# A change to a kernel

A Trainium2 kernel in Tile. Each change is traced through the code before it is run; then its result is given, and at the end why.

## The inputs

From the reference program:

~~~python
kernel_name = 'mk_gnn_resnorm_d1_gnn_r8_b32963'
def setup_inputs(seed: int=0):
    np.random.seed(seed)
    _w = jnp.asarray
    def _rec_inputs():
        import jax
        import jax.numpy as jnp
        _gk = jax.random.key(seed)
        x = -0.000202 + 1 * jax.random.normal(jax.random.fold_in(_gk, 1), (6250, 128), jnp.float32)
        src = jax.random.randint(jax.random.fold_in(_gk, 2), (100000,), 0, 6250, jnp.int32)
        dst = jax.random.randint(jax.random.fold_in(_gk, 3), (100000,), 0, 6250, jnp.int32)
        _o = jnp.argsort(dst, stable=True)
        src = src[_o]
        dst = dst[_o]
        edge_attr_4 = 0.000714719 + 1.00021 * jax.random.normal(jax.random.fold_in(_gk, 11), (100000, 4), jnp.float32)
        return (x, src, dst, edge_attr_4)
    x, src, dst, edge_attr_4 = _rec_inputs()
    def _L0_gnn_setup():
        import jax, jax.numpy as jnp
        import numpy as np
        N = 6250
        E = 100000
        H = 128
        ED = 4
        def layer_norm(x, g, b, eps=1e-05):
            mu = jnp.mean(x, axis=-1, keepdims=True)
            var = jnp.mean(jnp.square(x - mu), axis=-1, keepdims=True)
            return (x - mu) * jax.lax.rsqrt(var + eps) * g + b
        key = jax.random.key(seed)
        ks = jax.random.split(key, 12)
        def lin(k, fan_in, fan_out):
            bound = 1.0 / np.sqrt(fan_in)
            kw, kb = jax.random.split(k)
            W = jax.random.uniform(kw, (fan_in, fan_out), minval=-bound, maxval=bound, dtype=jnp.float32)
            b = jax.random.uniform(kb, (fan_out,), minval=-bound, maxval=bound, dtype=jnp.float32)
            return (W, b)
        node_features = jax.random.normal(ks[0], (N, H), dtype=jnp.float32)
        edge_index = jax.random.randint(ks[1], (2, E), 0, N, dtype=jnp.int32)
        edge_features = jax.random.normal(ks[2], (E, ED), dtype=jnp.float32)
        mW1, mb1 = lin(ks[3], 2 * H + ED, H)
        mW2, mb2 = lin(ks[4], H, H)
        uW1, ub1 = lin(ks[5], 2 * H, H)
        uW2, ub2 = lin(ks[6], H, H)
        ln_g = jnp.ones((H,), dtype=jnp.float32)
        ln_b = jnp.zeros((H,), dtype=jnp.float32)
        return {'node_features': node_features, 'edge_features': edge_features, 'mW1': mW1, 'mb1': mb1, 'mW2': mW2, 'mb2': mb2, 'uW1': uW1, 'ub1': ub1, 'uW2': uW2, 'ub2': ub2, 'ln_g': ln_g, 'ln_b': ln_b, 'edge_index': edge_index}
    _L0_gnn_all = _L0_gnn_setup()
    _L0_gnn_in = {k: v for k, v in _L0_gnn_all.items() if k in ('mW1', 'mb1', 'mW2', 'mb2', 'uW1', 'ub1', 'uW2', 'ub2', 'ln_g', 'ln_b')}
    del _L0_gnn_all
    return {'x': x, 'src': src, 'dst': dst, 'edge_attr_4': edge_attr_4, 'L0_gnn_mW1': _L0_gnn_in['mW1'], 'L0_gnn_mb1': _L0_gnn_in['mb1'], 'L0_gnn_mW2': _L0_gnn_in['mW2'], 'L0_gnn_mb2': _L0_gnn_in['mb2'], 'L0_gnn_uW1': _L0_gnn_in['uW1'], 'L0_gnn_ub1': _L0_gnn_in['ub1'], 'L0_gnn_uW2': _L0_gnn_in['uW2'], 'L0_gnn_ub2': _L0_gnn_in['ub2'], 'L0_gnn_ln_g': _L0_gnn_in['ln_g'], 'L0_gnn_ln_b': _L0_gnn_in['ln_b']}
~~~

## The kernel

This version passes the check below.

~~~python
from contextlib import ExitStack
import concourse.bass as bass
import concourse.tile as tile
from concourse import mybir
from concourse.masks import make_identity
from concourse._compat import with_exitstack
F32 = mybir.dt.float32
I32 = mybir.dt.int32
U8 = mybir.dt.uint8
AF = mybir.ActivationFunctionType
OP = mybir.AluOpType
AX = mybir.AxisListType
ENG = mybir.EngineType
PSUM = bass.MemoryType.PSUM
DRAM = bass.MemoryType.DRAM
P = 128
EPS = 1e-5
IN_RANGE = "indices of nodes, which the reference takes to be in range"
@with_exitstack
def kernel_body(
    ctx: ExitStack,
    tc: tile.TileContext,
    x: bass.AP,
    src: bass.AP,
    dst: bass.AP,
    edge_attr: bass.AP,
    mW1: bass.AP,
    mb1: bass.AP,
    mW2: bass.AP,
    mb2: bass.AP,
    uW1: bass.AP,
    ub1: bass.AP,
    uW2: bass.AP,
    ub2: bass.AP,
    ln_g: bass.AP,
    ln_b: bass.AP,
    out: bass.AP,
):
    nc = tc.nc
    N, H = x.shape
    E, ED = edge_attr.shape
    assert H == P and mW1.shape[0] == 2 * H + ED
    NT = -(-N // P)
    NP = NT * P
    G = 8
    GE = G * P
    NG = -(-E // GE)
    assert NG <= P
    W = 96
    NW = NP + W
    K1 = W + ED
    RB = 14
    AHEAD = 4
    LEAD = 2
    RAW = 5
    NQ = 4
    NM = 4
    BT = 4
    NC = 10
    EC = E // NC
    EQ = 80
    EJ = EC // EQ
    assert NG % RB == 0 and EC * NC == E and EJ * EQ == EC
    consts = ctx.enter_context(tc.tile_pool(name="consts", bufs=1))
    dram = ctx.enter_context(tc.tile_pool(name="dram", bufs=1, space=DRAM))
    fixed = ctx.enter_context(tc.tile_pool(name="fixed", bufs=1, space=PSUM))
    def groups(n, g):
        return [(i, min(g, n - i)) for i in range(0, n, g)]
    def bcast(name, row):
        t = consts.tile([P, H], F32, name=name)
        nc.sync.dma_start(t, row.rearrange("(o f) -> o f", o=1).to_broadcast([P, H]))
        return t
    batches = []
    for i0, n in groups(NT - 2, BT):
        batches.append((i0, n, (i0 + n) * P * E // (N * GE) + 1))
    batches.append((NT - 2, 2, NG))
    edges = ExitStack()
    edges.enter_context(tc.manual_schedule(engines={ENG.SP}))
    gath = edges.enter_context(tc.tile_pool(name="gath", bufs=AHEAD + 2))
    work = edges.enter_context(tc.tile_pool(name="edge", bufs=2))
    ps = edges.enter_context(tc.tile_pool(name="edge_ps", bufs=2, space=PSUM))
    def wide():
        return ps.tile([P, G, P], F32, name="pre")
    def narrow():
        return ps.tile([P, 2 * P], F32, name="pt")
    tables = ExitStack()
    tpool = tables.enter_context(tc.tile_pool(name="tables", bufs=1, side="right"))
    def by_group(a, pad):
        t = tpool.tile([P, GE], I32, name="list", bufs=2)
        full, rest = divmod(E, GE)
        low = full // 32 * 32
        if rest:
            nc.vector.memset(t[low:NG], pad)
        nc.sync.dma_start(t[:low], a[: low * GE].rearrange("(p j) -> p j", j=GE))
        for k in range(low, full):
            nc.sync.dma_start(t[k : k + 1], a[k * GE : (k + 1) * GE].rearrange("(o j) -> o j", o=1))
        if rest:
            nc.sync.dma_start(
                t[full : full + 1, :rest], a[full * GE :].rearrange("(o j) -> o j", o=1)
            )
        return t[:NG]
    def by_lane_now(g):
        t = consts.tile([P, G], I32, name=f"src{g}")
        nc.sync.dma_start(t, src[g * GE : (g + 1) * GE].rearrange("(i p) -> p i", p=P))
        return t
    src_0 = by_lane_now(0)
    x_sb = tpool.tile([P, NT, H], F32, name="x_sb")
    nf = N // P
    w1 = consts.tile([P, 2, H], F32, name="w1")
    src_l = by_group(src, 0)
    nc.scalar.dma_start(w1, mW1[: 2 * H].rearrange("(s k) f -> k s f", k=P))
    if N % P:
        nc.vector.memset(x_sb[:, nf, :], 0.0)
    for k, (i0, n) in enumerate(groups(nf, G)):
        eng = nc.sync if k % 2 else nc.scalar
        eng.dma_start(
            x_sb[:, i0 : i0 + n, :], x[i0 * P : (i0 + n) * P].rearrange("(i p) c -> p i c", p=P)
        )
    if N % P:
        nc.sync.dma_start(x_sb[: N - nf * P, nf, :], x[nf * P :])
    dst_l = by_group(dst, N)
    b1 = bcast("b1", mb1)
    mv = []
    for k in range(NM):
        t = consts.tile([K1, H], F32, name=f"mv{k}")
        nc.sync.dma_start(t[W:], mW1[2 * H :])
        mv.append(t)
    ident = consts.tile([P, P], F32, name="ident")
    make_identity(nc, ident)
    w_row_i = consts.tile([P, W], I32, name="w_row_i")
    nc.gpsimd.iota(w_row_i, pattern=[[1, W]], base=0, channel_multiplier=0)
    held_ps = fixed.tile([P, W + H], F32, name="held_ps")
    w_row, b_b = held_ps[:, :W], held_ps[:, W:]
    nc.vector.tensor_copy(w_row, w_row_i)
    p_col_i = consts.tile([P, 1], I32, name="p_col_i")
    nc.gpsimd.iota(p_col_i, pattern=[[0, 1]], base=0, channel_multiplier=1)
    p_col = consts.tile([P, 1], F32, name="p_col")
    nc.vector.tensor_copy(p_col, p_col_i)
    p_next = consts.tile([W, 1], F32, name="p_next")
    nc.vector.tensor_scalar(p_next, p_col[:W], 1.0, None, op0=OP.add)
    ones = consts.tile([P, P], F32, name="ones")
    nc.vector.memset(ones, 1.0)
    eps = consts.tile([P, 1], F32, name="eps")
    nc.vector.memset(eps, EPS)
    acc = consts.tile([P, NW], F32, name="acc")
    deg = consts.tile([1, NW], F32, name="deg")
    deg_g = consts.tile([W, NG], F32, name="deg_g")
    src_i = consts.tile([P, NG, G], I32, name="src_i")
    rel = consts.tile([P, NG, G], F32, name="rel")
    base_p = consts.tile([P, NG], F32, name="base_p")
    base_i = consts.tile([1, NG], I32, name="base_i")
    bad_i = consts.tile([1, 1], I32, name="bad_i")
    def by_lane(to, of):
        pt = wide()
        for i in range(G):
            nc.tensor.transpose(pt[:, i, :NG], of[:, i * P : (i + 1) * P], ident[:NG, :NG])
        nc.vector.tensor_copy(to.rearrange("c g i -> c i g"), pt[:, :, :NG])
    def to_row(col, n):
        pt = narrow()
        nc.tensor.transpose(pt[0:1, :n], col, ident[:n, :n])
        return pt[0:1, :n]
    src_n = work.tile([P, GE], F32, name="s")[:NG]
    nc.vector.tensor_copy(src_n, src_l)
    by_lane(src_i, src_n)
    def destination_lists():
        base_c = work.tile([NG, 1], F32, name="base_c", bufs=1)
        nc.vector.tensor_copy(base_c, dst_l[:, 0:1])
        rel_n = work.tile([P, GE], F32, name="s")[:NG]
        nc.vector.tensor_scalar(rel_n, dst_l, base_c, None, op0=OP.subtract)
        near_n = work.tile([P, GE], F32, name="s")[:NG]
        nc.vector.tensor_scalar(near_n, rel_n, float(W), -1.0, op0=OP.min, op1=OP.max)
        near_u = tpool.tile([NG, GE], U8, name="near_u")
        nc.vector.tensor_scalar(near_u, near_n, 1.0, None, op0=OP.add)
        nc.sync.dma_start(near_d[:, :], near_u)
        by_lane(rel, rel_n)
        base_f = work.tile([1, NG], F32, name="base_f", bufs=1)
        row = to_row(base_c, NG)
        nc.vector.tensor_copy(base_f, row)
        nc.vector.tensor_copy(base_i, row)
        p_b = narrow()
        nc.tensor.matmul(p_b[:, :NG], ones[0:1, :], base_f, start=True, stop=True)
        nc.vector.tensor_scalar(base_p, p_b[:, :NG], p_col, None, op0=OP.add)
        far = work.tile([NG, 2], F32, name="far", bufs=1)
        nc.vector.tensor_reduce(far[:, 0:1], rel_n, AX.X, OP.max)
        nc.vector.tensor_reduce(far[:, 1:2], rel_n, AX.X, OP.min)
        mid = (W - 1) / 2
        nc.vector.tensor_scalar(far, far, -mid, None, op0=OP.add)
        nc.vector.tensor_mul(far, far, far)
        nc.vector.tensor_reduce(far[:, 0:1], far, AX.X, OP.max)
        farthest = work.tile([1, 1], F32, name="farthest", bufs=1)
        nc.vector.tensor_reduce(farthest, to_row(far[:, 0:1], NG), AX.X, OP.max)
        bad = work.tile([1, 2], F32, name="bad", bufs=1)
        nc.vector.tensor_scalar(bad[:, 0:1], farthest, mid * mid, None, op0=OP.is_gt)
        below = work.tile([1, NG], F32, name="below", bufs=1)
        nc.vector.memset(below, 0.0)
        for i0, n, g in batches[:-1]:
            nc.vector.memset(below[:, g:], float((i0 + n) * P))
        nc.vector.tensor_sub(below, below, base_f)
        nc.vector.tensor_reduce(bad[:, 1:2], below, AX.X, OP.max)
        nc.vector.scalar_tensor_tensor(
            bad_i, bad[:, 1:2], 0.0, bad[:, 0:1], op0=OP.is_gt, op1=OP.max
        )
    tab_a = dram.tile([NP, H], F32, name="tab_a")
    tab_b = dram.tile([NW, H], F32, name="tab_b")
    ea_d = dram.tile([ED, NG * GE], F32, name="ea_d")
    near_d = dram.tile([NG, GE], U8, name="near_d")
    rows, bases, near = {}, {}, {}
    def fetch(g):
        if g >= NG:
            return
        rows[g] = gath.tile([P, G, H], F32, name="ga")
        for i in range(G):
            nc.gpsimd.indirect_dma_start(
                out=rows[g][:, i, :],
                out_offset=None,
                in_=x if g < RAW else tab_a[:, :],
                in_offset=bass.IndirectOffsetOnAxis(
                    ap=src_i[:, g, i : i + 1] if g else src_0[:, i : i + 1], axis=0
                ),
            )
    for g in range(RAW):
        fetch(g)
    turn = edges.enter_context(tc.tile_pool(name="turn", bufs=1))
    ea_l = {}
    def attributes(c):
        t = turn.tile([EQ, EJ * ED], F32, name="ea_l")
        chunk = edge_attr[c * EC : (c + 1) * EC]
        nc.sync.dma_start(t, chunk.rearrange("(q j) d -> q (j d)", q=EQ))
        ea_l[c] = t
    def attribute_rows(c):
        t = turn.tile([EQ, ED, EJ], F32, name="ea_t")
        nc.scalar.copy(t, ea_l.pop(c).rearrange("q (j d) -> q d j", d=ED))
        rows = ea_d[:, c * EC : (c + 1) * EC]
        nc.sync.dma_start(rows.rearrange("d (q j) -> q d j", q=EQ), t)
    def destinations(g):
        n = min(NQ, NG - g)
        t = work.tile([W, NQ, GE], U8, name="near")
        flat = near_d[g : g + n].rearrange("(o g) e -> o (g e)", o=1)
        nc.sync.dma_start(
            t[:, :n].rearrange("w g e -> w (g e)"), flat.to_broadcast([W, n * GE])
        )
        for k in range(n):
            near[g + k] = t[:, k, :]
    xT = consts.tile([P, NP], F32, name="xT")
    def by_node(t):
        return t[:NP].rearrange("(i p) f -> p i f", p=P)
    zeros = tpool.tile([W, H], F32, name="zeros")
    nc.vector.memset(zeros, 0.0)
    nc.sync.dma_start(tab_b[NP:NW], zeros)
    def product(i0, n, part):
        pm = wide()
        for i in range(n):
            cols = slice((i0 + i) * P, (i0 + i + 1) * P)
            nc.tensor.matmul(pm[:, i, :], xT[:, cols], w1[:, part, :], start=True, stop=True)
        return pm[:, :n]
    attributes(0)
    for k, (i0, n) in enumerate(groups(NT, G)):
        pt = wide()
        for i in range(n):
            nc.tensor.transpose(pt[:, i, :], x_sb[:, i0 + i, :], ident)
        nc.scalar.copy(xT[:, i0 * P : (i0 + n) * P], pt[:, :n, :].rearrange("p i f -> p (i f)"))
        pm = product(i0, n, 1)
        tb = tpool.tile([P, G, H], F32, name="t", bufs=2)
        nc.vector.tensor_add(tb[:, :n], pm, b1[:, None, :].to_broadcast([P, n, H]))
        nc.sync.dma_start(by_node(tab_b)[:, i0 : i0 + n, :], tb[:, :n])
        if k == 2:
            destination_lists()
            destinations(0)
    attribute_rows(0)
    for i0, n in groups(NT, G):
        pm = product(i0, n, 0)
        ta = tpool.tile([P, G, H], F32, name="t", bufs=2)
        nc.scalar.copy(ta[:, :n], pm)
        nc.sync.dma_start(by_node(tab_a)[:, i0 : i0 + n, :], ta[:, :n])
        cols = slice(i0 * P, NW if i0 + n == NT else (i0 + n) * P)
        nc.vector.memset(acc[:, cols], 0.0)
        nc.vector.memset(deg[:, cols], 0.0)
    if E < NG * GE:
        pad = tpool.tile([ED, NG * GE - E], F32, name="pad")
        nc.vector.memset(pad, 0.0)
        nc.sync.dma_start(ea_d[:, E:], pad)
    tables.close()
    w2u = consts.tile([P, H], F32, name="w2u")
    mb2u = consts.tile([1, H], F32, name="mb2u")
    u1x = consts.tile([P, H], F32, name="u1x")
    u2 = consts.tile([P, H], F32, name="u2")
    ub1_col = consts.tile([P, 1], F32, name="ub1_col")
    ub2_row = consts.tile([1, BT, H], F32, name="ub2_row")
    g_b = consts.tile([P, H], F32, name="g_b")
    raw_w = {}
    def load_weights():
        for name, shape in (("w2", [P, H]), ("u1a", [P, H]), ("mb2", [P, 1]), ("b", [P, H])):
            raw_w[name] = work.tile(shape, F32, name=f"raw_{name}", bufs=1)
        nc.sync.dma_start(raw_w["w2"], mW2)
        nc.sync.dma_start(raw_w["u1a"], uW1[P:])
        nc.sync.dma_start(raw_w["mb2"], mb2.rearrange("(f o) -> f o", o=1))
        nc.sync.dma_start(u1x, uW1[:P])
        nc.sync.dma_start(u2, uW2)
        nc.sync.dma_start(ub1_col, ub1.rearrange("(f o) -> f o", o=1))
        nc.sync.dma_start(
            ub2_row, ub2.rearrange("(o i f) -> o i f", o=1, i=1).to_broadcast([1, BT, H])
        )
        for t, row in ((g_b, ln_g), (raw_w["b"], ln_b)):
            nc.sync.dma_start(t, row.rearrange("(o f) -> o f", o=1).to_broadcast([P, H]))
    def fuse_weights():
        nc.scalar.copy(b_b, raw_w["b"])
        pt = narrow()
        nc.tensor.transpose(pt[:, :P], raw_w["w2"], ident)
        w2T = work.tile([P, P], F32, name="w2T", bufs=1)
        nc.scalar.copy(w2T, pt[:, :P])
        pm = narrow()
        nc.tensor.matmul(pm[:, :H], w2T, raw_w["u1a"], start=True, stop=True)
        nc.tensor.matmul(pm[0:1, H:], raw_w["mb2"], raw_w["u1a"], start=True, stop=True)
        nc.scalar.copy(w2u, pm[:, :H])
        nc.scalar.copy(mb2u, pm[0:1, H:])
    def node_batch(i0, n, work, ps):
        cols = slice(i0 * P, (i0 + n) * P)
        m = (min((i0 + n) * P, N) - i0 * P) // n
        assert m * n == min((i0 + n) * P, N) - i0 * P
        def rows_of(t):
            return t[i0 * P : i0 * P + m * n].rearrange("(p j) f -> p j f", j=n)
        def flat(t):
            return t[:, :n].rearrange("p i f -> p (i f)")
        def moments(v):
            mv = work.tile([P, BT, 2], F32, name="mv")
            for i in range(n):
                st = work.tile([P, 6], F32, name="st")
                nc.vector.bn_stats(st, v[:, i, :])
                nc.vector.bn_aggr(mv[:, i, :], st)
            return mv
        def std(mv):
            r = work.tile([P, BT], F32, name="r")
            nc.scalar.activation(r[:, :n], mv[:, :n, 1], AF.Sqrt, bias=eps)
            return r
        xs = work.tile([P, BT, H], F32, name="xs")
        if m < P:
            nc.vector.memset(xs[m // 32 * 32 :, :n], 0.0)
        nc.sync.dma_start(xs[:m, :n], rows_of(x))
        acc_b = work.tile([P, BT, P], F32, name="acc_b")
        nc.scalar.copy(flat(acc_b), acc[:, cols])
        deg_b = work.tile([1, BT, P], F32, name="deg_b")
        nc.scalar.copy(flat(deg_b), deg[:, cols])
        yield
        y = ps.tile([P, BT, H], F32, name="y")
        nc.tensor.matmul(flat(y), u1x, xT[:, cols], start=True, stop=False)
        nc.tensor.matmul(flat(y), w2u, flat(acc_b), start=False, stop=False)
        nc.tensor.matmul(flat(y), mb2u, flat(deg_b), start=False, stop=True)
        yield
        uT = work.tile([P, BT, P], F32, name="uT")
        nc.scalar.activation(flat(uT), flat(y), AF.Silu, bias=ub1_col)
        nc.tensor.matmul(flat(y), ones[0:1, :], flat(ub2_row), start=True, stop=False)
        by_p = flat(uT).rearrange("k (p j) -> k p j", j=n)
        for i in range(n):
            nc.tensor.matmul(y[:, i, :], by_p[:, :, i], u2, start=False, stop=i == n - 1)
        yield
        nc.vector.tensor_add(y[:, :n], y[:, :n], xs[:, :n])
        mv = moments(y)
        nc.vector.tensor_add(xs[:, :n], xs[:, :n], b_b[:, None, :].to_broadcast([P, n, H]))
        yield
        r = std(mv)
        yield
        nc.vector.reciprocal(r[:, :n], r[:, :n])
        z = work.tile([P, BT, H], F32, name="z")
        for i in range(n):
            nc.vector.scalar_tensor_tensor(
                y[:, i, :], y[:, i, :], mv[:, i, 0:1], g_b, op0=OP.subtract, op1=OP.mult
            )
            nc.vector.scalar_tensor_tensor(
                z[:, i, :], y[:, i, :], r[:, i : i + 1], xs[:, i, :], op0=OP.mult, op1=OP.add
            )
        mz = moments(z)
        yield
        rz = std(mz)
        yield
        nc.vector.reciprocal(rz[:, :n], rz[:, :n])
        shift = work.tile([P, BT], F32, name="shift")
        nc.vector.scalar_tensor_tensor(
            shift[:, :n], mz[:, :n, 0], -1.0, rz[:, :n], op0=OP.mult, op1=OP.mult
        )
        o = work.tile([P, BT, H], F32, name="o")
        for i in range(n):
            nc.scalar.activation(
                o[:, i, :], z[:, i, :], AF.Identity, bias=shift[:, i : i + 1], scale=rz[:, i : i + 1]
            )
        yield
        nc.sync.dma_start(rows_of(out), o[:m, :n])
    def advance(running):
        for b in list(running):
            if next(b, running) is running:
                running.remove(b)
    held = edges.enter_context(tc.tile_pool(name="held", bufs=1))
    NH = 3
    hbuf = []
    for k in range(NH):
        hbuf.append(held.tile([P, G, H], F32, name=f"h{k}"))
    NST = 3
    nodes = edges.enter_context(tc.tile_pool(name="nodes", bufs=1))
    node_ps = edges.enter_context(tc.tile_pool(name="node_ps", bufs=1, space=PSUM))
    stbuf = [held.tile([K1, GE], F32, name=f"st{k}") for k in range(NST)]
    def load_bases(g):
        _, vals = nc.values_load_multi_w_load_instructions(
            base_i[0:1, g : g + RB],
            engines=(ENG.SP, ENG.DVE),
            min_val=0,
            max_val=NP,
            skip_runtime_bounds_check_because=IN_RANGE,
        )
        for k, v in enumerate(vals):
            bases[g + k] = v
    def load(g):
        if g % NQ == 0 and g:
            destinations(g)
        if g % RB == 0:
            load_bases(g)
        nc.sync.dma_start(mv[g % NM][:W], tab_b[bass.ds(bases[g], W), :])
        nc.sync.dma_start(stbuf[g % NST][W:], ea_d[:, g * GE : (g + 1) * GE])
    def matrices(g):
        nc.vector.tensor_scalar(
            stbuf[g % NST][:W],
            near.pop(g),
            p_next,
            0.0,
            op0=OP.is_equal,
            op1=OP.add,
            accum_out=deg_g[:, g : g + 1],
        )
        oh = work.tile([P, G, W], F32, name="oh")
        nc.vector.tensor_tensor(
            oh,
            w_row[:, None, :].to_broadcast([P, G, W]),
            rel[:, g, :, None].to_broadcast([P, G, W]),
            op=OP.is_equal,
        )
        return oh
    def hidden(g):
        h = hbuf[g % NH]
        ga = rows.pop(g)
        raw = g < RAW
        if raw:
            px = wide()
            for i in range(G):
                nc.tensor.transpose(px[:, i, :], ga[:, i, :], ident)
            xg = work.tile([P, G, P], F32, name="s")
            nc.vector.tensor_copy(xg, px)
        pre = wide()
        st = stbuf[g % NST].rearrange("k (i c) -> k i c", i=G)
        for i in range(G):
            nc.tensor.matmul(pre[:, i, :], st[:, i, :], mv[g % NM], start=True, stop=not raw)
            if raw:
                nc.tensor.matmul(pre[:, i, :], xg[:, i, :], w1[:, 0, :], start=False, stop=True)
        if raw:
            nc.scalar.activation(h, pre, AF.Silu)
            return h
        s = work.tile([P, G, H], F32, name="s")
        nc.vector.tensor_add(s, ga, pre)
        nc.scalar.activation(h, s, AF.Silu)
        return h
    def by_nodes(g, h, oh):
        pt = narrow()
        nc.tensor.transpose(pt[0:1, P : P + W], deg_g[:, g : g + 1], ident[:W, :W])
        for i in range(G):
            nc.tensor.matmul(pt[:, :W], h[:, i, :], oh[:, i, :], start=i == 0, stop=i == G - 1)
        return pt
    def add(g, pt):
        for to, of in ((acc, pt[:, :W]), (deg, pt[0:1, P : P + W])):
            at = to[:, bass.ds(bases[g], W)]
            nc.vector.tensor_add(at, at, of)
    for g in range(LEAD):
        load(g)
    oh, h, pt, running = {0: matrices(0)}, {}, {}, []
    for g in range(NG + 2):
        if g == 3:
            load_weights()
        if g == 5:
            fuse_weights()
        for c in range(1, NC):
            if g == max(1, c * EC // GE - 8):
                attributes(c)
            if g == max(1, c * EC // GE - 8) + 1:
                attribute_rows(c)
        if g + AHEAD >= RAW:
            fetch(g + AHEAD)
        if g + LEAD < NG:
            load(g + LEAD)
        if g + 1 < NG:
            oh[g + 1] = matrices(g + 1)
        if g < NG:
            h[g] = hidden(g)
        if 0 <= g - 1 < NG:
            pt[g - 1] = by_nodes(g - 1, h.pop(g - 1), oh.pop(g - 1))
        if g - 2 >= 0:
            add(g - 2, pt.pop(g - 2))
        for i0, n, first in batches:
            if g - 1 == first:
                running.append(node_batch(i0, n, nodes, node_ps))
        advance(running)
    while running:
        advance(running)
    edges.close()
    def all_nodes():
        with tc.tile_pool(name="nodes_g", bufs=2) as nodes:
            with tc.tile_pool(name="nodes_g_ps", bufs=1, space=PSUM) as node_ps:
                for i0, n, _ in batches:
                    running = [node_batch(i0, n, nodes, node_ps)]
                    while running:
                        advance(running)
    bad = nc.values_load(bad_i[0:1, 0:1], min_val=0, max_val=1,
                         skip_runtime_bounds_check_because="the result of a comparison")
    with tc.If(bad > 0):
        general(tc, tab_a, tab_b, src_i, rel, base_p, ea_d, p_col, ident, mW1, acc, deg)
        all_nodes()
def general(tc, tab_a, tab_b, src_i, rel, base_p, ea_d, p_col, ident, mW1, acc, deg):
    nc = tc.nc
    NP, H = tab_a.shape
    _, NG, G = src_i.shape
    ED = ea_d.shape[0]
    GE = G * P
    WR = 144
    SPARE = NP
    NA = NP + P
    with ExitStack() as es:
        dram = es.enter_context(tc.tile_pool(name="g_dram", bufs=1, space=DRAM))
        keep = es.enter_context(tc.tile_pool(name="g_keep", bufs=1))
        ps = es.enter_context(tc.tile_pool(name="g_ps", bufs=1, space=PSUM))
        sums = dram.tile([NA, WR], F32, name="sums")
        zeros = keep.tile([P, WR], F32, name="zeros")
        nc.vector.memset(zeros, 0.0)
        for i in range(NA // P):
            nc.sync.dma_start(sums[i * P : (i + 1) * P], zeros)
        below = keep.tile([P, P], F32, name="below")
        col_i = keep.tile([P, P], I32, name="col_i")
        nc.gpsimd.iota(col_i, pattern=[[1, P]], base=0, channel_multiplier=-1)
        nc.vector.tensor_scalar(below, col_i, 0.0, None, op0=OP.is_lt)
        spare = keep.tile([P, 1], F32, name="spare")
        nc.vector.tensor_scalar(spare, p_col, float(SPARE), None, op0=OP.add)
        we = keep.tile([ED, H], F32, name="we")
        nc.sync.dma_start(we, mW1[2 * H :])
        dst_f = keep.tile([P, NG, G], F32, name="dst_f")
        base_b = keep.tile([P, NG], F32, name="base_b")
        nc.vector.tensor_scalar(base_b, base_p, p_col, None, op0=OP.subtract)
        nc.vector.tensor_tensor(
            dst_f, rel, base_b[:, :, None].to_broadcast([P, NG, G]), op=OP.add
        )
        h = keep.tile([P, G, WR], F32, name="h")
        nc.vector.memset(h[:, :, H:], 0.0)
        nc.vector.memset(h[:, :, H : H + 1], 1.0)
        with tc.For_i(0, NG, 1) as g:
            src_g = keep.tile([P, G], I32, name="src_g")
            nc.vector.tensor_copy(src_g, src_i[:, bass.ds(g, 1), :].rearrange("p g i -> p (g i)"))
            dst_g = keep.tile([P, G], F32, name="dst_g")
            nc.vector.tensor_copy(dst_g, dst_f[:, bass.ds(g, 1), :].rearrange("p g i -> p (g i)"))
            dst_gi = keep.tile([P, G], I32, name="dst_gi")
            nc.vector.tensor_copy(dst_gi, dst_g)
            ea_g = keep.tile([ED, GE], F32, name="ea_g")
            nc.sync.dma_start(ea_g, ea_d[:, bass.ds(g * GE, GE)])
            ga = keep.tile([P, G, H], F32, name="ga")
            gb = keep.tile([P, G, H], F32, name="gb")
            for i in range(G):
                for t, tab, idx in ((ga, tab_a, src_g), (gb, tab_b, dst_gi)):
                    nc.gpsimd.indirect_dma_start(
                        out=t[:, i, :],
                        out_offset=None,
                        in_=tab[:, :],
                        in_offset=bass.IndirectOffsetOnAxis(ap=idx[:, i : i + 1], axis=0),
                    )
            pre = ps.tile([P, G, H], F32, name="pre")
            for i in range(G):
                nc.tensor.matmul(
                    pre[:, i, :], ea_g[:, i * P : (i + 1) * P], we, start=True, stop=True
                )
            s = keep.tile([P, G, H], F32, name="s")
            nc.vector.tensor_add(s, ga, gb)
            nc.vector.tensor_add(s, s, pre)
            nc.scalar.activation(h[:, :, :H], s, AF.Silu)
            for i in range(G):
                d = dst_g[:, i : i + 1]
                pd = ps.tile([P, P], F32, name="pd")
                nc.tensor.transpose(pd, d.to_broadcast([P, P]), ident)
                same = keep.tile([P, P], F32, name="same")
                nc.vector.tensor_tensor(same, pd, d.to_broadcast([P, P]), op=OP.is_equal)
                before = keep.tile([P, P], F32, name="before")
                nc.vector.tensor_mul(before, same, below)
                n_before = keep.tile([P, 1], F32, name="n_before")
                nc.vector.tensor_reduce(n_before, before, AX.X, OP.add)
                shift = keep.tile([P, 1], F32, name="shift")
                nc.vector.tensor_tensor(shift, spare, d, op=OP.subtract)
                nc.vector.scalar_tensor_tensor(
                    shift, n_before, 0.0, shift, op0=OP.is_gt, op1=OP.mult
                )
                row = keep.tile([P, 1], I32, name="row")
                nc.vector.tensor_add(row, shift, d)
                ph = ps.tile([P, WR], F32, name="ph")
                nc.tensor.matmul(ph, same, h[:, i, :], start=True, stop=True)
                hs = keep.tile([P, WR], F32, name="hs")
                nc.vector.tensor_copy(hs, ph)
                nc.gpsimd.indirect_dma_start(
                    out=sums[:, :],
                    out_offset=bass.IndirectOffsetOnAxis(ap=row, axis=0),
                    in_=hs,
                    in_offset=None,
                    compute_op=OP.add,
                )
        for i in range(NP // P):
            part = keep.tile([P, WR], F32, name="part")
            nc.sync.dma_start(part, sums[i * P : (i + 1) * P])
            p_s = ps.tile([P, P], F32, name="p_s")
            nc.tensor.transpose(p_s, part[:, :H], ident)
            nc.vector.tensor_copy(acc[:, i * P : (i + 1) * P], p_s)
            p_d = ps.tile([1, P], F32, name="p_d")
            nc.tensor.transpose(p_d, part[:, H : H + 1], ident)
            nc.vector.tensor_copy(deg[:, i * P : (i + 1) * P], p_d)
_INS = [
    "x", "src", "dst", "edge_attr_4",
    "L0_gnn_mW1", "L0_gnn_mb1", "L0_gnn_mW2", "L0_gnn_mb2",
    "L0_gnn_uW1", "L0_gnn_ub1", "L0_gnn_uW2", "L0_gnn_ub2",
    "L0_gnn_ln_g", "L0_gnn_ln_b",
]
_OUTS = [((6250, 128), "float32")]
def kernel(**inputs):
    import numpy as _np
    import concourse.bacc as _bacc
    import concourse.tile as _tile
    from concourse import mybir as _mybir
    from concourse.bass_utils import run_bass_kernel_spmd as _run
    nc = _bacc.Bacc("TRN2", target_bir_lowering=False, num_devices=1)
    arrays, args = {}, []
    for name in _INS:
        a = _np.ascontiguousarray(inputs[name])
        arrays[f"in_{name}_dram"] = a
        args.append(nc.dram_tensor(f"in_{name}_dram", a.shape, _mybir.dt.from_np(a.dtype), kind="ExternalInput").ap())
    for i, (shape, dtype) in enumerate(_OUTS):
        dt = _mybir.dt.from_np(_np.dtype(dtype))
        args.append(nc.dram_tensor(f"out_{i}_dram", shape, dt, kind="ExternalOutput").ap())
    with _tile.TileContext(nc) as tc:
        kernel_body(tc, *args)
    r = _run(nc, [arrays], core_ids=[0])
    got = tuple(r.results[0][f"out_{i}_dram"] for i in range(len(_OUTS)))
    return got[0]
~~~

## The check

Each version is built for the chip and then run in the instruction-level simulator with its race detector on. The run must end, and the outputs must be finite and agree with the reference within bounds. A version can fail by a data race, a semaphore race, a deadlock, NaN or inf, wrong values, a read of memory that it has not written, or a refusal by the build. The simulator fills memory that was never written with NaN and refuses most reads of bytes that still belong to an earlier tile. Tile gives a tile its slot at its first write; tiles of one tag take their slots in the order in which the code first writes them, while other ready work may be reordered; a deadlock over slots is found when the kernel is built. The race detector takes semaphore waits and drains, with what follows from them, as order. Queue order serves between TensorE's matmuls and transposes, except in the row-tile case below; on another engine it does not order a compute instruction's write after an earlier compute instruction's read, whatever the distance. It also counts as data races, when nothing orders them, two engines on one PSUM bank and 32-partition quadrant, reads included; two matmuls from different row tiles of one tiling mode into one bank and quadrant; and two Pool instructions in which different Q7 cores both read or both write the same 16 partitions, the cores being counted from each operand's start partition. A wait on an engine's compute instruction covers its earlier compute instructions. Most reads of SBUF or PSUM bytes last written under another tensor's name are refused, padding included.

## Change 1, to the kernel above

~~~diff
--- before.py
+++ after.py
@@ -51,10 +51,11 @@
     K1 = W + ED
     RB = 14
     AHEAD = 4
-    LEAD = 2
+    LEAD = 4
     RAW = 5
+    MADE = 3
     NQ = 4
-    NM = 4
+    NM = 5
     BT = 4
     NC = 10
     EC = E // NC
@@ -75,14 +76,14 @@
         batches.append((i0, n, (i0 + n) * P * E // (N * GE) + 1))
     batches.append((NT - 2, 2, NG))
     edges = ExitStack()
-    edges.enter_context(tc.manual_schedule(engines={ENG.SP}))
+    edges.enter_context(tc.manual_schedule(engines={ENG.SP, ENG.PE, ENG.DVE, ENG.Activation}))
     gath = edges.enter_context(tc.tile_pool(name="gath", bufs=AHEAD + 2))
     work = edges.enter_context(tc.tile_pool(name="edge", bufs=2))
     ps = edges.enter_context(tc.tile_pool(name="edge_ps", bufs=2, space=PSUM))
     def wide():
-        return ps.tile([P, G, P], F32, name="pre")
+        return ps.tile([P, G, P], F32, name="pre", bufs=3)
     def narrow():
-        return ps.tile([P, 2 * P], F32, name="pt")
+        return wide()[:, :2, :].rearrange("p i f -> p (i f)")
     tables = ExitStack()
     tpool = tables.enter_context(tc.tile_pool(name="tables", bufs=1, side="right"))
     def by_group(a, pad):
@@ -129,8 +130,8 @@
     make_identity(nc, ident)
     w_row_i = consts.tile([P, W], I32, name="w_row_i")
     nc.gpsimd.iota(w_row_i, pattern=[[1, W]], base=0, channel_multiplier=0)
-    held_ps = fixed.tile([P, W + H], F32, name="held_ps")
-    w_row, b_b = held_ps[:, :W], held_ps[:, W:]
+    held_ps = fixed.tile([P, 5 * W], F32, name="held_ps")
+    w_row = held_ps[:, 4 * W :]
     nc.vector.tensor_copy(w_row, w_row_i)
     p_col_i = consts.tile([P, 1], I32, name="p_col_i")
     nc.gpsimd.iota(p_col_i, pattern=[[0, 1]], base=0, channel_multiplier=1)
@@ -253,21 +254,23 @@
             cols = slice((i0 + i) * P, (i0 + i + 1) * P)
             nc.tensor.matmul(pm[:, i, :], xT[:, cols], w1[:, part, :], start=True, stop=True)
         return pm[:, :n]
-    attributes(0)
-    for k, (i0, n) in enumerate(groups(NT, G)):
+    def turn_x(i0, n):
         pt = wide()
         for i in range(n):
             nc.tensor.transpose(pt[:, i, :], x_sb[:, i0 + i, :], ident)
         nc.scalar.copy(xT[:, i0 * P : (i0 + n) * P], pt[:, :n, :].rearrange("p i f -> p (i f)"))
+    attributes(0)
+    parts = groups(NT, G)
+    turn_x(*parts[0])
+    for k, (i0, n) in enumerate(parts):
+        if k + 1 < len(parts):
+            turn_x(*parts[k + 1])
         pm = product(i0, n, 1)
         tb = tpool.tile([P, G, H], F32, name="t", bufs=2)
         nc.vector.tensor_add(tb[:, :n], pm, b1[:, None, :].to_broadcast([P, n, H]))
         nc.sync.dma_start(by_node(tab_b)[:, i0 : i0 + n, :], tb[:, :n])
-        if k == 2:
-            destination_lists()
-            destinations(0)
-    attribute_rows(0)
-    for i0, n in groups(NT, G):
+    destination_lists()
+    for k, (i0, n) in enumerate(parts):
         pm = product(i0, n, 0)
         ta = tpool.tile([P, G, H], F32, name="t", bufs=2)
         nc.scalar.copy(ta[:, :n], pm)
@@ -275,6 +278,9 @@
         cols = slice(i0 * P, NW if i0 + n == NT else (i0 + n) * P)
         nc.vector.memset(acc[:, cols], 0.0)
         nc.vector.memset(deg[:, cols], 0.0)
+        if k == 2:
+            destinations(0)
+            attribute_rows(0)
     if E < NG * GE:
         pad = tpool.tile([ED, NG * GE - E], F32, name="pad")
         nc.vector.memset(pad, 0.0)
@@ -285,11 +291,12 @@
     u1x = consts.tile([P, H], F32, name="u1x")
     u2 = consts.tile([P, H], F32, name="u2")
     ub1_col = consts.tile([P, 1], F32, name="ub1_col")
-    ub2_row = consts.tile([1, BT, H], F32, name="ub2_row")
+    ub2_row = consts.tile([1, H], F32, name="ub2_row")
     g_b = consts.tile([P, H], F32, name="g_b")
+    b_b = consts.tile([P, H], F32, name="b_b")
     raw_w = {}
     def load_weights():
-        for name, shape in (("w2", [P, H]), ("u1a", [P, H]), ("mb2", [P, 1]), ("b", [P, H])):
+        for name, shape in (("w2", [P, H]), ("u1a", [P, H]), ("mb2", [P, 1])):
             raw_w[name] = work.tile(shape, F32, name=f"raw_{name}", bufs=1)
         nc.sync.dma_start(raw_w["w2"], mW2)
         nc.sync.dma_start(raw_w["u1a"], uW1[P:])
@@ -297,13 +304,10 @@
         nc.sync.dma_start(u1x, uW1[:P])
         nc.sync.dma_start(u2, uW2)
         nc.sync.dma_start(ub1_col, ub1.rearrange("(f o) -> f o", o=1))
-        nc.sync.dma_start(
-            ub2_row, ub2.rearrange("(o i f) -> o i f", o=1, i=1).to_broadcast([1, BT, H])
-        )
-        for t, row in ((g_b, ln_g), (raw_w["b"], ln_b)):
+        nc.sync.dma_start(ub2_row, ub2.rearrange("(o f) -> o f", o=1))
+        for t, row in ((g_b, ln_g), (b_b, ln_b)):
             nc.sync.dma_start(t, row.rearrange("(o f) -> o f", o=1).to_broadcast([P, H]))
     def fuse_weights():
-        nc.scalar.copy(b_b, raw_w["b"])
         pt = narrow()
         nc.tensor.transpose(pt[:, :P], raw_w["w2"], ident)
         w2T = work.tile([P, P], F32, name="w2T", bufs=1)
@@ -313,7 +317,7 @@
         nc.tensor.matmul(pm[0:1, H:], raw_w["mb2"], raw_w["u1a"], start=True, stop=True)
         nc.scalar.copy(w2u, pm[:, :H])
         nc.scalar.copy(mb2u, pm[0:1, H:])
-    def node_batch(i0, n, work, ps):
+    def node_batch(i0, n, work, new, y):
         cols = slice(i0 * P, (i0 + n) * P)
         m = (min((i0 + n) * P, N) - i0 * P) // n
         assert m * n == min((i0 + n) * P, N) - i0 * P
@@ -322,33 +326,40 @@
         def flat(t):
             return t[:, :n].rearrange("p i f -> p (i f)")
         def moments(v):
-            mv = work.tile([P, BT, 2], F32, name="mv")
+            mv = work.tile([P, BT, 2], F32, name="mv", bufs=2)
             for i in range(n):
-                st = work.tile([P, 6], F32, name="st")
+                st = work.tile([P, 6], F32, name="st", bufs=2)
                 nc.vector.bn_stats(st, v[:, i, :])
                 nc.vector.bn_aggr(mv[:, i, :], st)
             return mv
         def std(mv):
-            r = work.tile([P, BT], F32, name="r")
+            r = work.tile([P, BT], F32, name="r", bufs=2)
             nc.scalar.activation(r[:, :n], mv[:, :n, 1], AF.Sqrt, bias=eps)
             return r
-        xs = work.tile([P, BT, H], F32, name="xs")
+        xs = new("xs")
         if m < P:
             nc.vector.memset(xs[m // 32 * 32 :, :n], 0.0)
         nc.sync.dma_start(xs[:m, :n], rows_of(x))
-        acc_b = work.tile([P, BT, P], F32, name="acc_b")
+        acc_b = new("acc_b")
         nc.scalar.copy(flat(acc_b), acc[:, cols])
-        deg_b = work.tile([1, BT, P], F32, name="deg_b")
+        deg_b = new("deg_b", 1)
         nc.scalar.copy(flat(deg_b), deg[:, cols])
         yield
-        y = ps.tile([P, BT, H], F32, name="y")
+        y = y()
         nc.tensor.matmul(flat(y), u1x, xT[:, cols], start=True, stop=False)
         nc.tensor.matmul(flat(y), w2u, flat(acc_b), start=False, stop=False)
         nc.tensor.matmul(flat(y), mb2u, flat(deg_b), start=False, stop=True)
         yield
-        uT = work.tile([P, BT, P], F32, name="uT")
+        uT = new("uT")
         nc.scalar.activation(flat(uT), flat(y), AF.Silu, bias=ub1_col)
-        nc.tensor.matmul(flat(y), ones[0:1, :], flat(ub2_row), start=True, stop=False)
+        yield
+        nc.tensor.matmul(
+            y[:, :n],
+            ones[0:1, :],
+            ub2_row[:, None, :].to_broadcast([1, n, H]),
+            start=True,
+            stop=False,
+        )
         by_p = flat(uT).rearrange("k (p j) -> k p j", j=n)
         for i in range(n):
             nc.tensor.matmul(y[:, i, :], by_p[:, :, i], u2, start=False, stop=i == n - 1)
@@ -360,7 +371,7 @@
         r = std(mv)
         yield
         nc.vector.reciprocal(r[:, :n], r[:, :n])
-        z = work.tile([P, BT, H], F32, name="z")
+        z = new("z")
         for i in range(n):
             nc.vector.scalar_tensor_tensor(
                 y[:, i, :], y[:, i, :], mv[:, i, 0:1], g_b, op0=OP.subtract, op1=OP.mult
@@ -373,17 +384,24 @@
         rz = std(mz)
         yield
         nc.vector.reciprocal(rz[:, :n], rz[:, :n])
-        shift = work.tile([P, BT], F32, name="shift")
+        shift = work.tile([P, BT], F32, name="shift", bufs=2)
         nc.vector.scalar_tensor_tensor(
             shift[:, :n], mz[:, :n, 0], -1.0, rz[:, :n], op0=OP.mult, op1=OP.mult
         )
-        o = work.tile([P, BT, H], F32, name="o")
+        yield
+        o = z
         for i in range(n):
             nc.scalar.activation(
                 o[:, i, :], z[:, i, :], AF.Identity, bias=shift[:, i : i + 1], scale=rz[:, i : i + 1]
             )
         yield
         nc.sync.dma_start(rows_of(out), o[:m, :n])
+    def node_tiles(pool, ps):
+        return (
+            pool,
+            lambda name, p=P: pool.tile([p, BT, H], F32, name=name),
+            lambda: ps.tile([P, BT, H], F32, name="y"),
+        )
     def advance(running):
         for b in list(running):
             if next(b, running) is running:
@@ -393,7 +411,7 @@
     hbuf = []
     for k in range(NH):
         hbuf.append(held.tile([P, G, H], F32, name=f"h{k}"))
-    NST = 3
+    NST = 5
     nodes = edges.enter_context(tc.tile_pool(name="nodes", bufs=1))
     node_ps = edges.enter_context(tc.tile_pool(name="node_ps", bufs=1, space=PSUM))
     stbuf = [held.tile([K1, GE], F32, name=f"st{k}") for k in range(NST)]
@@ -414,7 +432,7 @@
             load_bases(g)
         nc.sync.dma_start(mv[g % NM][:W], tab_b[bass.ds(bases[g], W), :])
         nc.sync.dma_start(stbuf[g % NST][W:], ea_d[:, g * GE : (g + 1) * GE])
-    def matrices(g):
+    def node_matrix(g):
         nc.vector.tensor_scalar(
             stbuf[g % NST][:W],
             near.pop(g),
@@ -424,7 +442,8 @@
             op1=OP.add,
             accum_out=deg_g[:, g : g + 1],
         )
-        oh = work.tile([P, G, W], F32, name="oh")
+    def edge_matrix(g):
+        oh = work.tile([P, G, W], F32, name="oh", bufs=3)
         nc.vector.tensor_tensor(
             oh,
             w_row[:, None, :].to_broadcast([P, G, W]),
@@ -432,67 +451,81 @@
             op=OP.is_equal,
         )
         return oh
+    def products(g, xg=None):
+        pre = wide()
+        st = stbuf[g % NST].rearrange("k (i c) -> k i c", i=G)
+        for i in range(G):
+            nc.tensor.matmul(pre[:, i, :], st[:, i, :], mv[g % NM], start=True, stop=xg is None)
+            if xg is not None:
+                nc.tensor.matmul(pre[:, i, :], xg[:, i, :], w1[:, 0, :], start=False, stop=True)
+        return pre
     def hidden(g):
         h = hbuf[g % NH]
         ga = rows.pop(g)
-        raw = g < RAW
-        if raw:
+        if g < RAW:
             px = wide()
             for i in range(G):
                 nc.tensor.transpose(px[:, i, :], ga[:, i, :], ident)
             xg = work.tile([P, G, P], F32, name="s")
             nc.vector.tensor_copy(xg, px)
-        pre = wide()
-        st = stbuf[g % NST].rearrange("k (i c) -> k i c", i=G)
-        for i in range(G):
-            nc.tensor.matmul(pre[:, i, :], st[:, i, :], mv[g % NM], start=True, stop=not raw)
-            if raw:
-                nc.tensor.matmul(pre[:, i, :], xg[:, i, :], w1[:, 0, :], start=False, stop=True)
-        if raw:
-            nc.scalar.activation(h, pre, AF.Silu)
-            return h
-        s = work.tile([P, G, H], F32, name="s")
-        nc.vector.tensor_add(s, ga, pre)
-        nc.scalar.activation(h, s, AF.Silu)
+            nc.scalar.activation(h, products(g, xg), AF.Silu)
+        else:
+            s = work.tile([P, G, H], F32, name="s")
+            nc.vector.tensor_add(s, ga, pre.pop(g))
+            nc.scalar.activation(h, s, AF.Silu)
         return h
     def by_nodes(g, h, oh):
-        pt = narrow()
-        nc.tensor.transpose(pt[0:1, P : P + W], deg_g[:, g : g + 1], ident[:W, :W])
+        pt = held_ps[:, g % 2 * 2 * W : (g % 2 + 1) * 2 * W]
+        nc.tensor.transpose(pt[0:1, W:], deg_g[:, g : g + 1], ident[:W, :W])
         for i in range(G):
             nc.tensor.matmul(pt[:, :W], h[:, i, :], oh[:, i, :], start=i == 0, stop=i == G - 1)
         return pt
     def add(g, pt):
-        for to, of in ((acc, pt[:, :W]), (deg, pt[0:1, P : P + W])):
+        for to, of in ((acc, pt[:, :W]), (deg, pt[0:1, W:])):
             at = to[:, bass.ds(bases[g], W)]
             nc.vector.tensor_add(at, at, of)
     for g in range(LEAD):
         load(g)
-    oh, h, pt, running = {0: matrices(0)}, {}, {}, []
+    for g in range(MADE):
+        node_matrix(g)
+    pre, oh, h, pt, running = {}, {0: edge_matrix(0)}, {}, {}, []
     for g in range(NG + 2):
         if g == 3:
             load_weights()
         if g == 5:
             fuse_weights()
         for c in range(1, NC):
-            if g == max(1, c * EC // GE - 8):
+            if g == max(1, c * EC // GE - 10):
                 attributes(c)
-            if g == max(1, c * EC // GE - 8) + 1:
+            if g == max(1, c * EC // GE - 10) + 1:
                 attribute_rows(c)
         if g + AHEAD >= RAW:
             fetch(g + AHEAD)
         if g + LEAD < NG:
             load(g + LEAD)
-        if g + 1 < NG:
-            oh[g + 1] = matrices(g + 1)
+        if g + MADE < NG:
+            node_matrix(g + MADE)
+        if g >= RAW:
+            for k in range(g if g == RAW else g + MADE - 1, min(g + MADE, NG)):
+                pre[k] = products(k)
         if g < NG:
             h[g] = hidden(g)
+        if g + 1 < NG:
+            oh[g + 1] = edge_matrix(g + 1)
         if 0 <= g - 1 < NG:
             pt[g - 1] = by_nodes(g - 1, h.pop(g - 1), oh.pop(g - 1))
         if g - 2 >= 0:
             add(g - 2, pt.pop(g - 2))
         for i0, n, first in batches:
             if g - 1 == first:
-                running.append(node_batch(i0, n, nodes, node_ps))
+                tiles = node_tiles(nodes, node_ps)
+                if first == NG:
+                    tiles = (
+                        nodes,
+                        lambda name, p=P: gath.tile([P, G, H], F32, name="ga")[:p, :BT],
+                        lambda: wide()[:, :BT],
+                    )
+                running.append(node_batch(i0, n, *tiles))
         advance(running)
     while running:
         advance(running)
@@ -501,7 +534,7 @@
         with tc.tile_pool(name="nodes_g", bufs=2) as nodes:
             with tc.tile_pool(name="nodes_g_ps", bufs=1, space=PSUM) as node_ps:
                 for i0, n, _ in batches:
-                    running = [node_batch(i0, n, nodes, node_ps)]
+                    running = [node_batch(i0, n, *node_tiles(nodes, node_ps))]
                     while running:
                         advance(running)
     bad = nc.values_load(bad_i[0:1, 0:1], min_val=0, max_val=1,
~~~

### Trace

1. Hunks in order.
   - Constants: LEAD 2→4, NM 4→5, new MADE=3.
   - `manual_schedule` now also holds PE, DVE and Activation in code order.
   - `wide()` gets bufs=3, and `narrow()` becomes a view of a `wide()` tile, so tag "pt" goes.
   - `held_ps` becomes [P, 480]; `w_row` moves to columns 384..479 and `b_b` moves to SBUF.
   - Setup: `turn_x` runs one part ahead; `destination_lists`, `destinations(0)` and `attribute_rows(0)` move.
   - Weights: `ub2_row` shrinks to [1,H]; `b_b` is loaded by DMA.
   - `node_batch`: takes `new` and `y` callables, gains two yields, `o = z`, small tiles get bufs=2.
   - Edge loop: NST 3→5, `matrices` is split, `oh` gets bufs=3, `products` runs ahead, `by_nodes` writes into `held_ps`.
   - Last batch: uses "ga" and "pre" tiles.

2. PSUM space. One `wide()` tile is 8*128*4 = 4096 bytes, two banks; three make six. `held_ps` is 480*4 = 1920 bytes, one bank. `y` is 2048 bytes, one bank. The total is 8 of 8, so it fits. In `general`, `held_ps` 1 + pre 2 + pd, ph, p_s, p_d 4 = 7.

3. SBUF space. Consts come to about 92,900 bytes (acc, deg and xT take 76,032 of them). Then gath 24,576; work about 28,100; turn about 4,000; held 3*4096 + 5*4096 = 32,768; nodes about 10,500. The sum is about 192,900 of roughly 212,992. In setup, consts, gath, work and turn (149,600) stand beside the tables pool's 44,400, about 194,000. Neither is near the limit.

4. With four engines in code order, can a slot wait be circular? That needs a first write ahead, in code, of the last access to the tile whose slot it takes. Tag "pre" in setup: each tile is written and read before the next `wide()`. At g=5, `fuse_weights` uses two tiles and finishes reading them, then `products(k)` runs for k=5,6,7: three live. `hidden(5)` pops 5 in that trip. At g=6 `range(g + MADE - 1, ...)` gives only 8, whose slot is that of 5. For g≥5 no other `wide()` appears, since `by_nodes` uses `held_ps`. At g=96 the range is empty. The last batch asks for its `y` at trip 100, when none is live. No cycle.

5. Tag "oh": `oh[g + 1]` is written before `by_nodes(g - 1, ...)` reads, so g-1, g and g+1 are live: three, against `bufs=3`. The slot taken is that of g-2, read in the trip before. Tag "s": in `destination_lists`, rel_n and near_n are live together and src_n is already finished. Tag "near" has two slots: `load(8)` at g=4 calls `destinations(8)` and takes groups 0..3, whose last `near.pop(3)` was at g=0. Closed.

6. `stbuf` and `mv` rings of five. At trip g, `load(g + 4)` writes index (g-1)%5. `products(g-1)` ran in trip g-1 for g-1<5, and earlier otherwise. For g=5, load(9) takes buffer 4, read by products(4) at trip 4. `node_matrix(g + 3)` writes rows :96 of a buffer last used for g-2. products(5..7) at g=5 need node matrices made at trips 2, 3 and 4. Rows and matrices always precede their reader.

7. Is `ea_d` written before the earlier loads? `attributes(c)` runs at max(1, c*10000//1024 - 10): 1, 9, 19, ..., 77. Rows follow one trip later. Chunk 1 first matters to group 9, loaded at trip 5; its rows came at trip 2. Chunk 2 matters to group 19, loaded at trip 15; rows at 10. For c=9: group 87, loaded at 83, rows at 78. Chunk 0 is written in setup. Good.

8. `held_ps` under TensorE. Slots are columns 0..191 and 192..383, `w_row` 384..479. `by_nodes(g)` starts with `start=i == 0`, which clears written bits for the bank in all four quadrants. Does that destroy the other slot, not yet added, or `w_row`? The Trainium skill's PSUM page says `first_mm` clears only bits, not data, and no accumulation is open in the other slot: the eight matmuls of one g are consecutive. The deg transpose comes before its group, and its data stays. Slot reuse: `by_nodes(g)` at trip g+1 follows `add(g-2)` at trip g. Closed on values.

9. Same bank: DVE reads `w_row` and PE writes another column range. Unordered, that would be a collision. Both go through the one tile `held_ps`, and Tile serializes any same-bank pair of engines within a tensor. The order is code order on both sides, so no cycle follows.

10. first = 2(i0+n)+1, and NG for the last batch, so starts are at trips 10, 18, ..., 90, 96, 99. There are now eleven stages, 0..10. Spacing 8: the new stage 0 meets the old stage 8, and old xs ended at stage 6; new stage 1 writes `y`, old `y` ended at stage 6. Spacing 6 (90→96): `advance` runs the older first, so old stage 6 reads xs before the new DMA. `z` is rewritten at trip 102, while the old DMA out was at trip 100.

11. Spacing 3 (96→99): xs, acc_b, deg_b, uT and z of the last batch are five "ga" tiles of six slots, and rows 92..97 are finished by then. Shared mv, r and shift: C's mv at 103 takes B's first mv (last used 102); C's r at 104 takes B's first r (102); C's mz at 105 takes B's mz (104); C's rz at 106 takes B's rz (last read by the activation at 105). Two slots suffice.

12. Unwritten bytes in the last batch: n=2, m=117. `xs[96:, :2]` is zeroed, then rows :117 are loaded. `flat` takes only `[:, :n]`, and deg_b uses one partition. All read bytes are written.

13. New operands. The `ub2_row[:, None, :].to_broadcast([1, n, H])` moving operand has step 0, at most 512 columns, in one bank; both operands start at partition 0. It opens with start=True after the Silu read, and later matmuls accumulate on columns it has set. `b_b` is SBUF with `xs` SBUF in `tensor_add`: legal. `o = z` writes each element in place from one activation.

14. Registers: at trip 10, DVE keeps bases 8..13 beside 14 new ones, 20 against 18 before. The register count is not stated; the growth is small.

15. Weighing: no fault emerges. The riskiest new access is the PE writes beside `w_row` in one bank, closed by the single `held_ps` tile and by bits-only clearing; next is the three-deep "pre" ring, closed by `pre.pop(g)` before the next trip's `products`. The forecast is a pass, with residual doubt over registers and the build.

Verdict before the run: it passes the check (chance of passing: 85 in 100).

### Result

The version passed the check. It also gave the right result on a Trainium2 chip.

## Why change 1 passed

A near version deadlocked:

~~~text
DeadlockException: Deadlock detected!
Tile xs_6840 (needed by I-6841, InstMemset from kernel.py::341) is waiting for a slot of tag 'xs' (without tag= or offset=, a tile's tag is its name) of pool 'nodes' (bufs=1); all of that tag's slots are held by xs_6788.
Tile y_6860 (needed by I-6861, InstMatmult from kernel.py::349) is waiting for a slot of tag 'y' (without tag= or offset=, a tile's tag is its name) of pool 'node_ps' (bufs=1); all of that tag's slots are held by y_6810.
If the tiles on a line above must be live at the same time, raise bufs= for their tag or give some of them another tag.
  line 654, in kernel: with _tile.TileContext(nc) as tc:
~~~

From that version to this one (the hunks that bear on the fault; one other is left out):

~~~diff
--- before.py
+++ after.py
@@ -318,5 +318,5 @@
         nc.scalar.copy(w2u, pm[:, :H])
         nc.scalar.copy(mb2u, pm[0:1, H:])
-    def node_batch(i0, n, work, ps):
+    def node_batch(i0, n, work, new, y):
         cols = slice(i0 * P, (i0 + n) * P)
         m = (min((i0 + n) * P, N) - i0 * P) // n
@@ -327,29 +327,29 @@
             return t[:, :n].rearrange("p i f -> p (i f)")
         def moments(v):
-            mv = work.tile([P, BT, 2], F32, name="mv")
+            mv = work.tile([P, BT, 2], F32, name="mv", bufs=2)
             for i in range(n):
-                st = work.tile([P, 6], F32, name="st")
+                st = work.tile([P, 6], F32, name="st", bufs=2)
                 nc.vector.bn_stats(st, v[:, i, :])
                 nc.vector.bn_aggr(mv[:, i, :], st)
             return mv
         def std(mv):
-            r = work.tile([P, BT], F32, name="r")
+            r = work.tile([P, BT], F32, name="r", bufs=2)
             nc.scalar.activation(r[:, :n], mv[:, :n, 1], AF.Sqrt, bias=eps)
             return r
-        xs = work.tile([P, BT, H], F32, name="xs")
+        xs = new("xs")
         if m < P:
             nc.vector.memset(xs[m // 32 * 32 :, :n], 0.0)
         nc.sync.dma_start(xs[:m, :n], rows_of(x))
-        acc_b = work.tile([P, BT, P], F32, name="acc_b")
+        acc_b = new("acc_b")
         nc.scalar.copy(flat(acc_b), acc[:, cols])
-        deg_b = work.tile([1, BT, P], F32, name="deg_b")
+        deg_b = new("deg_b", 1)
         nc.scalar.copy(flat(deg_b), deg[:, cols])
         yield
-        y = ps.tile([P, BT, H], F32, name="y")
+        y = y()
         nc.tensor.matmul(flat(y), u1x, xT[:, cols], start=True, stop=False)
         nc.tensor.matmul(flat(y), w2u, flat(acc_b), start=False, stop=False)
         nc.tensor.matmul(flat(y), mb2u, flat(deg_b), start=False, stop=True)
         yield
-        uT = work.tile([P, BT, P], F32, name="uT")
+        uT = new("uT")
         nc.scalar.activation(flat(uT), flat(y), AF.Silu, bias=ub1_col)
         yield
@@ -372,5 +372,5 @@
         yield
         nc.vector.reciprocal(r[:, :n], r[:, :n])
-        z = work.tile([P, BT, H], F32, name="z")
+        z = new("z")
         for i in range(n):
             nc.vector.scalar_tensor_tensor(
@@ -385,5 +385,5 @@
         yield
         nc.vector.reciprocal(rz[:, :n], rz[:, :n])
-        shift = work.tile([P, BT], F32, name="shift")
+        shift = work.tile([P, BT], F32, name="shift", bufs=2)
         nc.vector.scalar_tensor_tensor(
             shift[:, :n], mz[:, :n, 0], -1.0, rz[:, :n], op0=OP.mult, op1=OP.mult
@@ -397,4 +397,10 @@
         yield
         nc.sync.dma_start(rows_of(out), o[:m, :n])
+    def node_tiles(pool, ps):
+        return (
+            pool,
+            lambda name, p=P: pool.tile([p, BT, H], F32, name=name),
+            lambda: ps.tile([P, BT, H], F32, name="y"),
+        )
     def advance(running):
         for b in list(running):
@@ -513,5 +519,12 @@
         for i0, n, first in batches:
             if g - 1 == first:
-                running.append(node_batch(i0, n, nodes, node_ps))
+                tiles = node_tiles(nodes, node_ps)
+                if first == NG:
+                    tiles = (
+                        nodes,
+                        lambda name, p=P: gath.tile([P, G, H], F32, name="ga")[:p, :BT],
+                        lambda: wide()[:, :BT],
+                    )
+                running.append(node_batch(i0, n, *tiles))
         advance(running)
     while running:
~~~

The easiest place to break is the last node batch. Batches start at trips 90, 96 and 99, and `manual_schedule` now keeps PE, DVE and Activation in code order. At trip 99 the 96 batch has only reached its `u2` matmuls. Its DVE reads of `xs` come at trip 100 (`tensor_add`) and trip 102 (`z`). The new batch has m=117, so its first DVE instruction is the memset of `xs`.

In the near version that memset needed the one `xs` slot of `nodes`. xs_6788, the 96 batch's tile (only the last batch has m < P and runs that memset, so the holder is the batch before it), holds it until DVE instructions that stand behind the memset, so the wait closes on itself. The `y` line of the message is likely the same pair: PE waits for a bank whose remaining DVE readers are stuck.

Here, under `if first == NG:`, the large tiles come from tag "ga" and `y` from `wide()`. The gathered rows are finished after trip 97 and no "pre" tile is live, so all six "ga" slots are free for the five tiles that need one, and a "pre" slot is free for `y`.

The `bufs=2` on `mv` and `r` is needed too: the new `mv` is written at 103 while the older `mz` is read at 104, and the new `r` is written at 104 while the older `rz` is read by the activations at 105. With one slot DVE would block again on `mv`, and Activation on `r` (not run).

The deciding rule, that a tile waits for its slot at first write, is given with the check; the message applies it.

The trace in hindsight. The forecast was right. Step 11 decided it: five "ga" tiles in six slots, and two slots each for `mv` and `r`; step 4 showed "pre" free at trip 100. The weighing in step 15 put the PE writes beside `w_row` first, though the near version broke at the slots of step 11.

Step 6 is false in "and earlier otherwise": `products(5)` runs in trip 5, which is g-1 for g=6. It still precedes `load(10)` at trip 6.

Step 14 rested on an unstated register count; the pass shows that 20 bases on DVE fit. The result also settles the step 15 doubt about the build, and the chip run gave the right result.

To carry over. When engines are fixed to code order and staggered batches share single-slot tags, take the closest pair of starts and check that each first write of the newer batch stands, on its engine, after the older tile's last access, or give the newer batch other slots.
